# A change to a kernel

A Trainium2 kernel in Tile for eight cores. Each change is traced through the code before it is run; then its result is given, and at the end why.

## The inputs

From the reference program:

~~~python
kernel_name = 'mk_prb_d1_jaxref_r4_c28868'
~~~

The reference program's inputs, by name, type and shape, before any split over the cores:

~~~text
L0_attn_x: bfloat16 [4, 512, 512]
L0_attn_Wq: bfloat16 [512, 512]
L0_attn_bq: bfloat16 [512]
L0_attn_Wk: bfloat16 [512, 512]
L0_attn_bk: bfloat16 [512]
L0_attn_Wv: bfloat16 [512, 512]
L0_attn_bv: bfloat16 [512]
L0_attn_Wo: bfloat16 [512, 512]
L0_attn_bo: bfloat16 [512]
L0_ffn_gate_cp: bfloat16 [8134]
L0_ffn_up_cp: bfloat16 [8134]
L0_ffn_down_cp: bfloat16 [8134]
~~~

## The kernel

This version passes the check below.

~~~python
import numpy as np
import ml_dtypes
import concourse.bass as bass
from concourse import mybir
from concourse.libnrt import ArmIdentity, get_dma_mask_from_physical
BF = mybir.dt.bfloat16
F32 = mybir.dt.float32
I32 = mybir.dt.int32
AF = mybir.ActivationFunctionType
OP = mybir.AluOpType
ET = mybir.EngineType
AX = mybir.AxisListType
NCTRL = 8134
NB, BQ, NTAP = 52, 20, 6
KR = BQ * NTAP
XW = 1024
PADL = 16
SAFE = 60.0
QS = float(1.0 / np.sqrt(32.0))
GROUPS = [list(range(8))]
UNITS = {4: (0, 0, 4), 5: (0, 4, 8), 6: (1, 0, 4), 7: (1, 4, 6), 8: (1, 6, 8)}
NARM = 128
KOFF = [0, 512, 896, 1152]
def input_shard_spec():
    return {
        "L0_attn_x": (("core_b", "hbm"), None, None),
        "L0_attn_Wq": (None, "core_a"),
        "L0_attn_Wk": (None, "core_a"),
        "L0_attn_Wv": (None, "core_a"),
        "L0_attn_Wo": ("core_a", None),
        "L0_attn_bq": ("core_a",),
        "L0_attn_bk": ("core_a",),
        "L0_attn_bv": ("core_a",),
    }
def _xq(ql):
    return (ql // 140) * 139 + ql % 140
def _spline_tables():
    n = 2048 * 512
    t = np.linspace(0.0, NCTRL - 1.0, n, dtype=np.float64)
    i = np.clip(np.floor(t).astype(np.int64), 0, NCTRL - 2)
    f = (t - i).astype(np.float32).astype(np.float64)
    f2, f3 = f * f, f * f * f
    co = np.stack([0.5 * (-f + 2 * f2 - f3), 0.5 * (2 - 5 * f2 + 3 * f3),
                   0.5 * (f + 4 * f2 - 3 * f3), 0.5 * (-f2 + f3)])
    idx = np.stack([np.clip(i + k, 0, NCTRL - 1) for k in (-1, 0, 1, 2)])
    nt = np.zeros((8, BQ, NTAP, NB, 128), np.float64)
    base = []
    ql = np.arange(1024)
    x = _xq(ql)
    pp = np.arange(128)
    for c in range(8):
        s = (1024 * c + ql)[:, None] * 128 + pp[None, :]
        ix = idx[:, s] - x[None, :, None]
        lo = int(ix.min())
        assert ix.max() - lo < NTAP, (c, lo, ix.max())
        base.append(lo)
        for k in range(4):
            np.add.at(nt, (c, (ql % BQ)[:, None], ix[k] - lo, (ql // BQ)[:, None], pp[None, :]), co[k][s])
    assert min(base) + PADL >= 0
    assert max(base) + NTAP + XW <= NCTRL + PADL
    return nt.reshape(8, KR, NB * 128).astype(ml_dtypes.bfloat16), base
SLOPE = 2.0 ** (-0.5 * (np.arange(16) + 1))
def _attn_tables():
    out = np.zeros((8, 128, 40), np.float32)
    for c in range(8):
        half = c // 4
        for g in range(2):
            for qt in range(4):
                for h in range(4):
                    out[c, :, g * 16 + qt * 4 + h] = SLOPE[half * 8 + g * 4 + h] * (384 - 128 * qt)
        out[c, :, 32] = 1.0 / 16 if half else 1.0
        for h in range(4):
            out[c, 32 * h, 36 + h] = 1.0
    return out
def _bf(a):
    return np.asarray(a, np.float32).astype(ml_dtypes.bfloat16)
def _shift_tables():
    out = np.zeros((8, 128, 2, 512), ml_dtypes.bfloat16)
    q = np.arange(512)
    for c in range(8):
        for g in range(2):
            for h in range(4):
                sl = SLOPE[c // 4 * 8 + g * 4 + h]
                hi = _bf(sl)
                lo = _bf(sl - np.float32(hi))
                o = out[c, 32 * h:32 * h + 32, g]
                o[0] = _bf(-sl * (q - 511.0))
                for r in range(1, 16):
                    o[r] = _bf((q % 128) // 8 == r - 1)
                o[16] = o[18] = hi
                o[17] = o[19] = lo
    return out
def _aug_tables():
    out = np.zeros((32, 4, 2, 128), np.float32)
    k = np.arange(128)
    out[0] = 1.0
    for r in range(1, 16):
        out[r, :, 0, :] = np.where(k >= 8 * r, -30000.0, 0.0)
    for kt in range(4):
        out[16:18, kt] = 128.0 * kt - 512.0
        out[18:20, kt] = k + 1.0
    return np.tile(_bf(out), (4, 1, 1, 1))
def _const_tables():
    out = np.zeros((128, 128 + BQ * 2 + 128 + 32), np.float32)
    out[:, 0:128] = np.eye(128)
    for r in range(KR):
        out[r, 128 + r // NTAP] = 1.0
        out[r, 128 + BQ + r // NTAP] = 0.5
    out[:, 168:296] = 1.0
    a = np.arange(128)
    out[:, 296:328] = a[:, None] // 32 == np.arange(32)[None, :] % 4
    return _bf(out)
def kernel(tc, ins, outs):
    nc = tc.nc
    x_d = ins["L0_attn_x"]
    wq_d, wk_d, wv_d, wo_d = (ins["L0_attn_W" + s] for s in "qkvo")
    bq_d, bk_d, bv_d, bo_d = (ins["L0_attn_b" + s] for s in "qkvo")
    cps = [ins["L0_ffn_%s_cp" % s] for s in ("gate", "up", "down")]
    out_d = outs[0].rearrange("b s d -> (b s) d")
    nt_np, base = _spline_tables()
    NTD = nc.inline_tensor(nt_np, name="spline_nt")
    ATD = nc.inline_tensor(_attn_tables(), name="attn_tab")
    STD = nc.inline_tensor(_shift_tables(), name="shift_tab")
    GTD = nc.inline_tensor(_aug_tables(), name="aug_tab")
    CTD = nc.inline_tensor(_const_tables(), name="const_tab")
    for c in range(8):
        assert (c * 65066 + 883) // 64 == base[c] + PADL
    sb = tc.sbuf_pool(name="sb", bufs=1)
    psF = tc.psum_pool(name="psF", bufs=2)
    psC = tc.psum_pool(name="psC", bufs=2)
    dr = tc.tile_pool(name="dr", bufs=1, space=bass.MemoryType.DRAM)
    wk = tc.sbuf_pool(name="wkp", bufs=3)
    with sb as sb, psF as psF, psC as psC, dr as dr, wk as wkp, tc.manual_schedule():
        phase = {}
        def open_banks(bufs):
            if phase:
                phase["cm"].__exit__(None, None, None)
            phase["cm"] = tc.psum_pool(name="psA%d" % len(phase), bufs=bufs)
            phase["pool"] = phase["cm"].__enter__()
            phase[len(phase)] = None
        def bank1(name):
            return phase["pool"].tile([128, 512], F32, name=name, tag="A")
        def bank4(name):
            return phase["pool"].tile([128, 4, 512], F32, name=name, tag="A")
        def bankF(name):
            return psF.tile([128, 512], F32, name=name, tag="F")
        def bankC(name):
            return psC.tile([128, 512], F32, name=name, tag="C")
        cpad = dr.tile([2 * PADL + 3 * NCTRL], BF, name="cpad")
        def cpd(w):
            return dict(out=cpad[PADL + w * NCTRL:PADL + (w + 1) * NCTRL].rearrange("(a b) -> a b", a=14), in_=cps[w][:].rearrange("(a b) -> a b", a=14))
        warm = sb.tile([128, 512], BF, name="warm")
        nc.vector.memset(warm[:], 0.0)
        x_sb = sb.tile([128, 4, 512], BF, name="x_sb")
        xr = x_d[0].rearrange("(t p) f -> p t f", p=128)
        wsb = {}
        for nm_, d in (("q", wq_d), ("k", wk_d), ("v", wv_d)):
            wsb[nm_] = sb.tile([128, 4, 256], BF, name="w" + nm_)
        actw = sb.tile([128, 2], F32, name="actw")
        eps = sb.tile([128, 1], F32, name="eps")
        nc.vector.memset(eps[:], 1e-5)
        for t in range(4):
            (nc.scalar if t % 2 else nc.sync).dma_start(out=x_sb[:, t, :], in_=xr[:, t, :])
        nc.scalar.activation(actw[:, 0:1], warm[:, 0:1], AF.Sqrt)
        for w in range(3):
            nc.gpsimd.dma_start(**cpd(w))
        ends, pads = cpad[0:PADL], cps[0][0:PADL]
        nc.scalar.dma_start(out=bass.AP(tensor=ends.tensor, offset=ends.offset, ap=[[PADL + 3 * NCTRL, 2], [1, PADL]]),
                            in_=bass.AP(tensor=pads.tensor, offset=pads.offset, ap=[[0, 2], [1, PADL]]))
        ct = sb.tile([128, 328], BF, name="ct")
        nc.sync.dma_start(out=ct[:], in_=CTD[:])
        ident, rmask, rmaskh, ones = ct[:, 0:128], ct[0:KR, 128:148], ct[0:KR, 148:168], ct[:, 168:296]
        hsel = ct[:, 296:328]
        pid = nc.sync.partition_id()
        bqk = sb.tile([128, 4], BF, name="bqk")
        nc.gpsimd.dma_start(out=wsb["q"][:], in_=wq_d[:].rearrange("(c p) n -> p c n", p=128))
        cpx = sb.tile([KR, 3, XW], BF, name="cpx")
        off = nc.sync.snap((pid * 65066 + 883) // 64)
        nt = sb.tile([KR, NB, 128], BF, name="nt")
        def ntload(a, b):
            nc.sync.dma_start(out=nt[:, a:b, :].rearrange("p a b -> p (a b)"),
                              in_=NTD[bass.ds(pid, 1), :, a * 128:b * 128].rearrange("a p f -> (a p) f"))
        bvb = sb.tile([128, 256], BF, name="bvb")
        nc.sync.dma_start(out=wsb["k"][:], in_=wk_d[:].rearrange("(c p) n -> p c n", p=128))
        nc.sync.dma_start(out=bqk[:, 0:2], in_=bq_d[:].rearrange("(g p) -> p g", p=128))
        nc.sync.dma_start(out=bqk[:, 2:4], in_=bk_d[:].rearrange("(g p) -> p g", p=128))
        srcw = cpad[bass.ds(off, 2 * NCTRL + XW)]
        for w in range(3):
            nc.sync.dma_start(out=cpx[:, w, :], in_=bass.AP(tensor=srcw.tensor, offset=srcw.offset + w * NCTRL, ap=[[0, BQ], [1, NTAP], [1, XW]]))
        nc.sync.dma_start(out=wsb["v"][:], in_=wv_d[:].rearrange("(c p) n -> p c n", p=128))
        ntload(0, 24)
        nc.sync.dma_start(out=bvb[:], in_=bv_d[:].unsqueeze(0).to_broadcast([128, 256]))
        ntload(24, 40)
        ntload(40, 52)
        at = sb.tile([128, 40], F32, name="at")
        nc.sync.dma_start(out=at[:], in_=ATD[bass.ds(pid, 1), :, :].rearrange("a p f -> (a p) f"))
        nm = sb.tile([128, 2, 512], BF, name="nm")
        nc.sync.dma_start(out=nm[:], in_=STD[bass.ds(pid, 1), :, :, :].rearrange("a p g f -> (a p) g f"))
        aug = sb.tile([128, 4, 2, 128], BF, name="aug")
        nc.sync.dma_start(out=aug[:], in_=GTD[:])
        bob = sb.tile([128, 512], BF, name="bob")
        nc.sync.dma_start(out=bob[:], in_=bo_d[:].unsqueeze(0).to_broadcast([128, 512]))
        wo = sb.tile([128, 2, 512], BF, name="wo")
        nc.sync.dma_start(out=wo[:], in_=wo_d[:].rearrange("(g p) n -> p g n", p=128))
        pidv = nc.vector.partition_id()
        halfv = pidv // 4
        def warmup(n):
            wp = bankC("wp")
            for _ in range(n):
                nc.tensor.matmul(wp[:], lhsT=warm[:, 0:128], rhs=warm[:], start=True, stop=True)
        gu = [sb.tile([128, 2, 2, 4, 128], BF, name="gu%d" % i) for i in range(1, 4)]
        dw = sb.tile([128, 8, 512], BF, name="dw")
        rb = [sb.tile([128, 512], BF, name="rb%d" % i) for i in range(2)]
        ob = [[sb.tile([128, k, 256], BF, name="ob%d%d" % (i, k)) for k in (3, 4)] for i in range(4)]
        warmup(8)
        arms = {a.logical: a for a in (ArmIdentity(k, n=NARM) for k in range(NARM))}
        def mask(a, b):
            return get_dma_mask_from_physical(a.pa.phys, b.pa.phys)
        def bits(m):
            return bin(m).count("1")
        def send(arm, peer, dst, src, sem):
            cc.remote_dma(dst, src, remote_sem=sem, pid=peer.pa.pnc, routing_id=peer.pa.rid, dma_engine_mask=mask(arm, peer))
        bqf = sb.tile([128, 4], F32, name="bqf")
        st = sb.tile([128, 4, 6], F32, name="st")
        mv = sb.tile([128, 4, 2], F32, name="mv")
        ve = sb.tile([128, 4], F32, name="ve")
        rs = sb.tile([128, 4], F32, name="rs")
        xn = sb.tile([128, 4, 512], BF, name="xn")
        xnT = sb.tile([128, 4, 512], BF, name="xnT")
        def stats(t):
            nc.vector.bn_stats(st[:, t, :], x_sb[:, t, :])
        def aggr(t):
            nc.vector.bn_aggr(mv[:, t, :], st[:, t, :])
        def rstd(t):
            nc.scalar.activation(ve[:, t:t + 1], mv[:, t, 1:2], AF.Sqrt, bias=eps[:])
        def recs(t):
            nc.vector.reciprocal(rs[:, t:t + 1], ve[:, t:t + 1])
        def norm(t):
            nc.vector.tensor_scalar(xn[:, t, :], x_sb[:, t, :], mv[:, t, 0:1], rs[:, t:t + 1], op0=OP.subtract, op1=OP.mult)
        def xpose(t):
            tp = psF.tile([128, 4, 128], BF, name="tp", tag="F")
            for c in range(4):
                nc.tensor.transpose(tp[:, c, :], xn[:, t, c * 128:(c + 1) * 128], ident)
            nc.scalar.copy(xnT[:, :, t * 128:(t + 1) * 128], tp[:])
        cc_cm = tc.collective(replica_groups=GROUPS, shared_outs=[t[:] for t in gu + [dw] + rb] + [o[:] for p in ob for o in p], sems=14)
        cc = cc_cm.__enter__()
        wt = sb.tile([128, 512], F32, name="wt")
        nc.gpsimd.iota(wt[:], pattern=[[1, 512]], base=-511, channel_multiplier=0, allow_small_or_imprecise_dtypes=True)
        nc.gpsimd.affine_select(wt[:, 384:512], wt[:, 384:512], pattern=[[-1, 128]], compare_op=OP.is_ge, fill=-3e7, base=0, channel_multiplier=1)
        qT = sb.tile([128, 2, 512], BF, name="qT")
        kT = sb.tile([128, 2, 512], BF, name="kT")
        v = sb.tile([128, 4, 256], BF, name="v")
        R = sb.tile([KR, NB, 3, BQ], BF, name="R")
        wgu = sb.tile([128, 2, 2, 4, 128], BF, name="wgu")
        wd8 = sb.tile([128, 2, 4, 512], BF, name="wd8")
        M = sb.tile([128, 2, 4, 4], F32, name="M")
        Mt = sb.tile([128, 4, 4, 32], BF, name="Mt")
        P = [sb.tile([128, 4, 1280], BF, name="P%d" % g) for g in range(2)]
        ctx = sb.tile([128, 2, 2, 2, 128], BF, name="ctx")
        pq = []
        def qq(t):
            if t == 0:
                pq.extend(bankC("pq") for _ in range(2))
            for g in range(2):
                for c in range(4):
                    nc.tensor.matmul(pq[g][:, t * 128:(t + 1) * 128], lhsT=wsb["q"][:, c, g * 128:(g + 1) * 128], rhs=xnT[:, c, t * 128:(t + 1) * 128],
                                     start=c == 0, stop=c == 3)
            if t == 3:
                for g in range(2):
                    nc.scalar.activation(qT[:, g, :], pq[g][:], AF.Identity, bias=bqf[:, g:g + 1], scale=QS)
        pk = []
        def kk(t):
            if t == 0:
                pk.extend(bank1("pk") for _ in range(2))
            for g in range(2):
                for c in range(4):
                    nc.tensor.matmul(pk[g][:, t * 128:(t + 1) * 128], lhsT=wsb["k"][:, c, g * 128:(g + 1) * 128], rhs=xnT[:, c, t * 128:(t + 1) * 128],
                                     start=c == 0, stop=c == 3)
            if t == 3:
                nc.scalar.activation(kT[:, 0, :], pk[0][:], AF.Identity, bias=bqf[:, 2:3])
                nc.vector.tensor_scalar(kT[:, 1, :], pk[1][:], bqf[:, 3:4], None, op0=OP.add)
        pvs = {}
        def vv(t):
            t2, tt = t // 2, t % 2
            if tt == 0:
                pvs[t2] = bank1("pv")[:].rearrange("p (a b) -> p a b", a=2)
            for c in range(4):
                nc.tensor.matmul(pvs[t2][:, tt, :], lhsT=xnT[:, c, t * 128:(t + 1) * 128], rhs=wsb["v"][:, c, :], start=c == 0, stop=c == 3)
        def vev(t2):
            nc.vector.tensor_tensor(v[:, t2 * 2:t2 * 2 + 2, :], pvs[t2], bvb[:].unsqueeze(1).to_broadcast([128, 2, 256]), op=OP.add)
        def masks(w):
            m = rmaskh if w == 2 else rmask
            i0 = cpx[:, w, 0:973]
            i0 = bass.AP(tensor=i0.tensor, offset=i0.offset, ap=[list(i0.ap[0]), [139, 7], [20, 7], [1, 20]])
            nc.vector.tensor_tensor(R[:, 0:49, w, :].rearrange("p (g b) q -> p g b q", g=7), i0,
                                    m.unsqueeze(1).unsqueeze(1).to_broadcast([KR, 7, 7, BQ]), op=OP.mult)
            nc.vector.tensor_tensor(R[:, 49:51, w, :], cpx[:, w, 973:1013].rearrange("p (b q) -> p b q", b=2),
                                    m.unsqueeze(1).to_broadcast([KR, 2, BQ]), op=OP.mult)
            nc.vector.tensor_tensor(R[:, 51, w, 0:4], cpx[:, w, 1013:1017], m[:, 0:4], op=OP.mult)
        spl = {}
        def spline(bk):
            ps = spl[bk] = bank1("ps")[:, 0:480].rearrange("p (w q) -> p w q", w=3)
            nq = 160 if bk < 6 else 64
            for b8 in range(8):
                b = bk * 8 + b8
                if b >= NB:
                    break
                m = min(BQ, nq - b8 * BQ)
                nc.tensor.matmul(ps[:, :, b8 * BQ:b8 * BQ + m], lhsT=nt[:, b, :], rhs=R[:, b, :, 0:m], start=True, stop=True)
        def splineg(bk, act):
            nq = 160 if bk < 6 else 64
            o0, no = bk * 40, nq // 4
            lo = o0
            while lo < o0 + no:
                hi = min(o0 + no, (lo // 128 + 1) * 128)
                dst, src = wgu[:, lo // 128, :, :, lo % 128:lo % 128 + hi - lo], spl[bk][:, 0:2, (lo - o0) * 4:(hi - o0) * 4].rearrange("p w (o c) -> p w c o", c=4)
                (nc.scalar.copy if act else nc.vector.tensor_copy)(dst, src)
                lo = hi
        def splined(bk, act):
            nq = 160 if bk < 6 else 64
            dst = wd8[:, :, 0, :].rearrange("p h (i o) -> p h i o", i=8)[:, :, :, bk * 10:bk * 10 + nq // 16]
            src = spl[bk][:, 2, 0:nq].rearrange("p (o h i) -> p h i o", h=2, i=8)
            (nc.scalar.copy if act else nc.vector.tensor_copy)(dst, src)
        def smax(g, qt):
            kw = (qt + 1) * 128
            s2 = bank4("s2")
            for h in range(4):
                r = slice(32 * h, 32 * h + 32)
                nc.tensor.matmul(s2[:, h, 0:kw], lhsT=qT[r, g, qt * 128:qt * 128 + 128], rhs=kT[r, g, 0:kw], start=True, stop=True)
            for h in range(4):
                full = wkp.tile([128, 512], F32, name="full")
                nc.vector.scalar_tensor_tensor(full[:, 0:kw], wt[:, 512 - kw:512], float(SLOPE[g * 4 + h]), s2[:, h, 0:kw], op0=OP.mult, op1=OP.add)
                nc.vector.reduce_max(M[:, g, qt, h:h + 1], full[:, 0:kw], axis=AX.X)
        def nmx(g):
            nc.vector.memset(Mt[:], 0.0)
            nc.vector.tensor_tensor(Mt[:, :, :, 0], at[:, g * 16:g * 16 + 16].rearrange("p (a b) -> p a b", a=4), M[:, g], op=OP.subtract)
            tp = phase["pool"].tile([128, 4, 1024], BF, name="tpm", tag="A")[:, :, 0:128]
            for qt in range(4):
                nc.tensor.transpose(tp[:, qt, :], Mt[:, qt].rearrange("p a b -> p (a b)"), ident)
            for h in range(4):
                r = slice(32 * h, 32 * h + 1)
                nc.vector.tensor_copy(nm[r, g, :].rearrange("p (a b) -> p a b", a=4), tp[r])
        def sexp(g, kt):
            n = 512 - kt * 128
            s1 = bank4("s1")
            for h in range(4):
                r = slice(32 * h, 32 * h + 32)
                nc.tensor.matmul(s1[:, h, 0:n], lhsT=kT[r, g, kt * 128:kt * 128 + 128], rhs=qT[r, g, kt * 128:512], start=True, stop=False)
            for h in range(4):
                r = slice(32 * h, 32 * h + 32)
                nc.tensor.matmul(s1[:, h, 0:128], lhsT=aug[r, kt, 0, :], rhs=nm[r, g, kt * 128:kt * 128 + 128], start=False, stop=kt == 3)
            if kt < 3:
                for h in range(4):
                    r = slice(32 * h, 32 * h + 32)
                    nc.tensor.matmul(s1[:, h, 128:n], lhsT=aug[r, kt, 1, :], rhs=nm[r, g, kt * 128 + 128:512], start=False, stop=True)
            nc.scalar.activation(P[g][:, :, KOFF[kt]:KOFF[kt] + n], s1[:, :, 0:n], AF.Exp)
            dg = P[g][:, :, KOFF[kt]:KOFF[kt] + 128]
            nc.gpsimd.affine_select(dg, dg, pattern=[[0, 4], [1, 128]], compare_op=OP.is_ge, fill=0.0, base=0, channel_multiplier=-1)
        pcl = {}
        def av(g, kt):
            n = 512 - kt * 128
            if kt == 0:
                pcl[g] = (bankC("pc"), bankC("pl"))
            pc, pl = pcl[g]
            for h in range(4):
                r = slice(32 * h, 32 * h + 32)
                nc.tensor.matmul(pc[r, kt * 128:512], lhsT=v[:, kt, (g * 4 + h) * 32:(g * 4 + h) * 32 + 32], rhs=P[g][:, h, KOFF[kt]:KOFF[kt] + n],
                                 start=kt == 0, stop=kt == 3)
            for h in range(4):
                r = slice(32 * h, 32 * h + 32)
                nc.tensor.matmul(pl[r, kt * 128:512], lhsT=ones[:, 0:32], rhs=P[g][:, h, KOFF[kt]:KOFF[kt] + n], start=kt == 0, stop=kt == 3)
        rds = {}
        def recip(g):
            dt_ = sb.tile([128, 16, 32], F32, name="dt%d" % g)
            nc.vector.transpose(dt_[:].rearrange("p a b -> p (a b)"), pcl[g][1][:])
            rds[g] = dt_
        def recip2(g):
            dt_ = rds[g]
            rf = sb.tile([128, 16], F32, name="rf%d" % g)
            rds[g] = sb.tile([128, 512], F32, name="rd%d" % g)
            nc.vector.reciprocal(rf[:], dt_[:, :, 0])
            nc.vector.tensor_copy(dt_[:], rf[:].unsqueeze(2).to_broadcast([128, 16, 32]))
            nc.vector.transpose(rds[g][:], dt_[:].rearrange("p a b -> p (a b)"))
        def ctxo(g, half):
            po = halfv if half else 1 - halfv
            c = slice(half * 256, half * 256 + 256)
            nc.vector.tensor_tensor(ctx[:, g, :, bass.ds(po, 1), :].rearrange("p s a t -> p s (a t)"), pcl[g][0][:, c].rearrange("p (s t) -> p s t", s=2),
                                    rds[g][:, c].rearrange("p (s t) -> p s t", s=2), op=OP.mult)
        sq = sb.tile([128, 2, 2, 512], BF, name="sq")
        def square(eng, w, g):
            eng.tensor_tensor(sq[:, w, g, :], (qT, kT)[w][:, g, :], (qT, kT)[w][:, g, :], op=OP.mult)
        def norms():
            pn = bankC("pn")
            for i in range(4):
                w, g = i // 2, i % 2
                nc.tensor.matmul(pn[32 * i:32 * i + 32, :], lhsT=hsel, rhs=sq[:, w, g, :], start=True, stop=True)
            return pn
        def nmax(pn):
            mx = sb.tile([128, 1], BF, name="mx")
            nc.vector.reduce_max(mx[:], pn[:], axis=AX.X)
            return mx
        fq = {}
        def flag(pn, mx):
            nc.tensor.matmul(pn[0:1, 0:128], lhsT=mx[:], rhs=ident, start=True, stop=True)
            fq["row"] = sb.tile([1, 128], F32, name="row")
            nc.vector.tensor_copy(fq["row"][:], pn[0:1, 0:128])
        def flag2():
            bnd = sb.tile([1, 1], F32, name="bnd")
            jk = sb.tile([1, 64], F32, name="jk")
            row = fq["row"]
            nc.vector.tensor_tensor_reduce(out=jk[:], in0=row[:, 0:64], in1=row[:, 64:128], scale=1.0, scalar=0.0, op0=OP.mult, op1=OP.max, accum_out=bnd[:])
            fl = sb.tile([1, 1], I32, name="fl")
            nc.vector.tensor_scalar(fl[:], bnd[:], SAFE * SAFE, None, op0=OP.is_gt)
            return fl
        def true_max(fl):
            unsafe = nc.values_load(fl[0:1, 0:1], engines=(ET.PE, ET.DVE))
            with tc.If(unsafe == 1, preferred_fallthrough_block=False):
                for g in range(2):
                    for qt in range(4):
                        smax(g, qt)
                    nmx(g)
        def sendgu():
            for arm in tc.SwitchCoreId([ET.Pool], n=NARM):
                for i in range(1, 4):
                    peer = arms[arm.logical ^ i]
                    send(arm, peer, gu[i - 1][:], wgu[:], cc.sems[i - 1])
                for i in range(1, 4):
                    cc.wait_inc(cc.sems[i - 1], bits(mask(arms[arm.logical ^ i], arm)), acquire=[gu[i - 1][:]])
        v8 = wd8[:].rearrange("p h d (u v f) -> p h d u v f", u=2, v=2)
        def spread(d):
            if d == 1:
                for e in range(2):
                    nc.gpsimd.tensor_copy(v8[:, :, 1, :, e], v8[:, :, 0, :, 1 - e])
            else:
                for e in range(2):
                    nc.gpsimd.tensor_copy(v8[:, :, d, e], v8[:, :, d - 2, 1 - e])
        def senddw():
            inc = cc.remote_dma_broadcast_einops(dw[:], wd8[:].rearrange("p a b f -> p (a b) f"), remote_sem=cc.sems[3], rearrange="R p S f -> S p R f")
            cc.wait_inc(cc.sems[3], inc, acquire=[dw[:]])
        it_sb = sb.tile([128, 2, 8, 2, 128], BF, name="it_sb")
        xo = sb.tile([128, 4, 2, 2, 128], BF, name="xo")
        xb = sb.tile([128, 2, 512], F32, name="xb")
        its = {}
        def ffn(i, w, post=True):
            if i < 4:
                ks, rhs = range(2 * i, 2 * i + 2), xo[:, :, 0].rearrange("p c a b -> p c (a b)")
            else:
                po, a, b = UNITS[i]
                ks, rhs = range(a, b), xo[:, :, 1, po]
            n = 256 if i < 4 else 128
            pt = psC.tile([128, len(ks), n], F32, name="pgu", tag="C") if i >= 7 and w == 1 else psF.tile([128, len(ks), n], F32, name="pgu", tag="F")
            for j, k in enumerate(ks):
                for c in range(4):
                    nc.tensor.matmul(pt[:, j, :], lhsT=(gu[k // 2 - 1] if k > 1 else wgu)[:, k % 2, w, c, :],
                                     rhs=rhs[:, c], start=c == 0, stop=c == 3)
            if post:
                ffnpost(i, w, pt)
            return pt
        def ffnpost(i, w, pt):
            if i < 4:
                ks, dst, n = range(2 * i, 2 * i + 2), it_sb[:, 0, 2 * i:2 * i + 2].rearrange("p k a b -> p k (a b)"), 256
            else:
                po, a, b = UNITS[i]
                ks, dst, n = range(a, b), it_sb[:, 1, a:b, po], 128
            if w == 0:
                th = wkp.tile([128, len(ks), n], F32, name="th")
                nc.scalar.activation(th[:], pt[:], AF.Tanh, scale=0.5)
                sg = wkp.tile([128, len(ks), n], BF, name="sg")
                nc.vector.scalar_tensor_tensor(sg[:], th[:], 1.0, pt[:], op0=OP.add, op1=OP.mult)
                its[i] = sg
            else:
                nc.vector.tensor_tensor(dst, its[i][:], pt[:], op=OP.mult)
        part = sb.tile([128, 2, 512], BF, name="part")
        mine = [sb.tile([128, 512], BF, name="mine%d" % i) for i in range(2)]
        accs = {}
        def oproj(st_, po, lo=0, hi=512, start=False, stop=False):
            if start:
                accs[st_, po, lo] = bank1("acc")[:, 0:hi - lo]
            for g in range(2):
                nc.tensor.matmul(accs[st_, po, lo], lhsT=ctx[:, g, st_, po, :], rhs=wo[:, g, lo:hi], start=start and g == 0, stop=stop and g == 1)
        def down(st_, po, lo=0, hi=512, ks=range(8), start=False, stop=False):
            if start:
                accs[st_, po, lo] = bank1("acc")[:, 0:hi - lo]
            for k in ks:
                nc.tensor.matmul(accs[st_, po, lo], lhsT=it_sb[:, st_, k, po, :], rhs=dw[:, lo // 64:hi // 64, k * 64:(k + 1) * 64],
                                 start=start and k == ks[0], stop=stop and k == ks[-1])
        def pcopy(st_):
            nc.scalar.copy(part[:, st_, :], accs[st_, 0, 0])
        def addpart(st_):
            nc.vector.tensor_tensor(xb[:, st_, :], xb[:, st_, :], rb[st_][:], op=OP.add)
        def final(st_, lo, hi):
            nc.vector.tensor_tensor(mine[st_][:, lo:hi], accs[st_, 1, lo], xb[:, st_, lo:hi], op=OP.add)
        def exchange(parts, halves=()):
            for arm in tc.SwitchCoreId([ET.Pool], n=NARM):
                r = arm.logical % 8
                root, peer = arms[arm.logical - r], arms[arm.logical ^ 4]
                for n, s_, lo, hi in parts if r else ():
                    far = r // 4
                    send(arm, root, ob[n][far][:, r - (4 if far else 1), :], mine[s_][:, lo:hi], cc.sems[6 + 2 * n + far])
                for s_ in halves:
                    send(arm, peer, rb[s_][:], part[:, s_, :], cc.sems[4 + s_])
                for s_ in halves:
                    cc.wait_inc(cc.sems[4 + s_], bits(mask(peer, arm)), acquire=[rb[s_][:]])
                if r == 0:
                    for n, s_, lo, hi in parts:
                        for far, ks in ((0, range(1, 4)), (1, range(4, 8))):
                            cc.wait_inc(cc.sems[6 + 2 * n + far], sum(bits(mask(arms[arm.logical + k], root)) for k in ks), acquire=[ob[n][far][:]])
        def store(parts):
            with tc.If(pid == 0):
                for n, st_, lo, hi in parts:
                    dst = out_d.rearrange("(r t p) f -> p r t f", r=8, t=2)[:, :, st_, lo:hi]
                    nc.sync.dma_start(out=dst[:, 0], in_=mine[st_][:, lo:hi])
                for n, st_, lo, hi in parts:
                    dst = out_d.rearrange("(r t p) f -> p r t f", r=8, t=2)[:, :, st_, lo:hi]
                    nc.sync.dma_start(out=dst[:, 2:8:2], in_=ob[n][0][:])
                    nc.sync.dma_start(out=dst[:, 1:8:2], in_=ob[n][1][:])
        def xos(half):
            po = halfv if half else 1 - halfv
            nc.vector.tensor_copy(xo[:, :, :, bass.ds(po, 1), :].rearrange("p c s a t -> p c s (a t)"), xnT[:, :, half * 256:half * 256 + 256].rearrange("p c (s t) -> p c s t", s=2))
        def xbias():
            nc.vector.tensor_tensor(xb[:], x_sb[:, bass.ds(halfv * 2, 2), :], bob[:].unsqueeze(1).to_broadcast([128, 2, 512]), op=OP.add)
        open_banks(4)
        stats(0)
        aggr(0)
        rstd(0)
        stats(1)
        aggr(1)
        rstd(1)
        recs(0)
        norm(0)
        xpose(0)
        stats(2)
        aggr(2)
        recs(1)
        norm(1)
        rstd(2)
        xpose(1)
        stats(3)
        aggr(3)
        recs(2)
        norm(2)
        rstd(3)
        qq(0)
        qq(1)
        recs(3)
        norm(3)
        xpose(2)
        nc.vector.tensor_scalar(bqf[:, 0:2], bqk[:, 0:2], QS, None, op0=OP.mult)
        nc.vector.tensor_copy(bqf[:, 2:4], bqk[:, 2:4])
        kk(0)
        xpose(3)
        kk(1)
        xos(0)
        for w in range(3):
            masks(w)
        qq(2)
        qq(3)
        square(nc.gpsimd, 0, 1)
        nc.gpsimd.tensor_scalar(wt[:], wt[:], at[:, 32:33], None, op0=OP.mult)
        xos(1)
        square(nc.vector, 0, 0)
        kk(2)
        kk(3)
        square(nc.vector, 1, 0)
        square(nc.vector, 1, 1)
        nc.scalar.activation(actw[:, 1:2], warm[:, 0:1], AF.Exp)
        for t in range(4):
            vv(t)
        vev(0)
        pn = norms()
        mx = nmax(pn)
        vev(1)
        for bk in range(3):
            spline(bk)
        flag(pn, mx)
        fl = flag2()
        splineg(0, True)
        splined(0, True)
        splineg(1, False)
        splined(1, False)
        splineg(2, True)
        splined(2, True)
        for bk in (3, 4):
            spline(bk)
        splineg(3, False)
        splined(3, False)
        splineg(4, True)
        for bk in (5, 6):
            spline(bk)
        splineg(5, False)
        splineg(6, True)
        sendgu()
        splined(5, False)
        splined(4, True)
        splined(6, True)
        p0 = [ffn(0, w, post=False) for w in range(2)]
        open_banks(1)
        true_max(fl)
        spread(1)
        spread(2)
        for w in range(2):
            ffnpost(0, w, p0[w])
        sexp(0, 0)
        spread(3)
        sexp(0, 1)
        av(0, 0)
        ffn(1, 0)
        sexp(0, 2)
        av(0, 1)
        ffn(1, 1)
        sexp(0, 3)
        senddw()
        av(0, 2)
        ffn(4, 0)
        sexp(1, 0)
        av(0, 3)
        recip(0)
        ffn(4, 1)
        recip2(0)
        ffn(6, 0)
        ctxo(0, 0)
        ctxo(0, 1)
        sexp(1, 1)
        ffn(6, 1)
        ffn(2, 0)
        sexp(1, 2)
        av(1, 0)
        ffn(2, 1)
        sexp(1, 3)
        av(1, 1)
        ffn(3, 0)
        av(1, 2)
        av(1, 3)
        recip(1)
        ffn(3, 1)
        recip2(1)
        ffn(5, 0)
        ctxo(1, 0)
        ctxo(1, 1)
        ffn(5, 1)
        xbias()
        open_banks(4)
        for st_ in range(2):
            down(st_, 0, start=True)
            oproj(st_, 0, stop=True)
            pcopy(st_)
        exchange([], (0, 1))
        addpart(0)
        for lo, hi in ((0, 256), (256, 512)):
            oproj(0, 1, lo, hi, start=True)
            down(0, 1, lo, hi, stop=True)
            final(0, lo, hi)
        early = [(0, 0, 0, 256), (1, 0, 256, 512)]
        exchange(early)
        store(early)
        addpart(1)
        ffn(7, 0)
        ffn(7, 1)
        ffn(8, 0)
        ffn(8, 1)
        oproj(1, 1, 0, 256, start=True)
        down(1, 1, 0, 256, range(8), stop=True)
        oproj(1, 1, 256, 512, start=True)
        down(1, 1, 256, 512, range(8), stop=True)
        final(1, 0, 256)
        final(1, 256, 512)
        last = [(2, 1, 0, 256), (3, 1, 256, 512)]
        exchange(last)
        store(last)
        phase["cm"].__exit__(None, None, None)
        cc_cm.__exit__(None, None, None)
~~~

## The check

Each version is built for the chip and then run in the instruction-level simulator with its race detector on. The run must end, and the outputs must be finite and agree with the reference within bounds. A version can fail by a data race, a semaphore race, a deadlock, NaN or inf, wrong values, a read of memory that it has not written, or a refusal by the build. The simulator fills memory that was never written with NaN and refuses most reads of bytes that still belong to an earlier tile. Tile gives a tile its slot at its first write; tiles of one tag take their slots in the order in which the code first writes them, while other ready work may be reordered; a deadlock over slots is found when the kernel is built.

## Change 1, to the kernel above

~~~diff
--- before.py
+++ after.py
@@ -187,10 +187,11 @@
         srcw = cpad[bass.ds(off, 2 * NCTRL + XW)]
         for w in range(3):
             nc.sync.dma_start(out=cpx[:, w, :], in_=bass.AP(tensor=srcw.tensor, offset=srcw.offset + w * NCTRL, ap=[[0, BQ], [1, NTAP], [1, XW]]))
+        ntload(0, 16)
         nc.sync.dma_start(out=wsb["v"][:], in_=wv_d[:].rearrange("(c p) n -> p c n", p=128))
-        ntload(0, 24)
+        ntload(16, 32)
         nc.sync.dma_start(out=bvb[:], in_=bv_d[:].unsqueeze(0).to_broadcast([128, 256]))
-        ntload(24, 40)
+        ntload(32, 40)
         ntload(40, 52)
         at = sb.tile([128, 40], F32, name="at")
         nc.sync.dma_start(out=at[:], in_=ATD[bass.ds(pid, 1), :, :].rearrange("a p f -> (a p) f"))
@@ -241,7 +242,7 @@
             tp = psF.tile([128, 4, 128], BF, name="tp", tag="F")
             for c in range(4):
                 nc.tensor.transpose(tp[:, c, :], xn[:, t, c * 128:(c + 1) * 128], ident)
-            nc.scalar.copy(xnT[:, :, t * 128:(t + 1) * 128], tp[:])
+            (nc.vector.tensor_copy if t == 2 else nc.scalar.copy)(xnT[:, :, t * 128:(t + 1) * 128], tp[:])
         cc_cm = tc.collective(replica_groups=GROUPS, shared_outs=[t[:] for t in gu + [dw] + rb] + [o[:] for p in ob for o in p], sems=14)
         cc = cc_cm.__enter__()
         wt = sb.tile([128, 512], F32, name="wt")
@@ -283,7 +284,7 @@
         def vv(t):
             t2, tt = t // 2, t % 2
             if tt == 0:
-                pvs[t2] = bank1("pv")[:].rearrange("p (a b) -> p a b", a=2)
+                pvs[t2] = bankC("pv")[:].rearrange("p (a b) -> p a b", a=2)
             for c in range(4):
                 nc.tensor.matmul(pvs[t2][:, tt, :], lhsT=xnT[:, c, t * 128:(t + 1) * 128], rhs=wsb["v"][:, c, :], start=c == 0, stop=c == 3)
         def vev(t2):
@@ -299,7 +300,7 @@
             nc.vector.tensor_tensor(R[:, 51, w, 0:4], cpx[:, w, 1013:1017], m[:, 0:4], op=OP.mult)
         spl = {}
         def spline(bk):
-            ps = spl[bk] = bank1("ps")[:, 0:480].rearrange("p (w q) -> p w q", w=3)
+            ps = spl[bk] = (bankC if bk == 5 else bank1)("ps")[:, 0:480].rearrange("p (w q) -> p w q", w=3)
             nq = 160 if bk < 6 else 64
             for b8 in range(8):
                 b = bk * 8 + b8
@@ -544,97 +545,100 @@
         qq(1)
         recs(3)
         norm(3)
+        nc.scalar.activation(actw[:, 1:2], warm[:, 0:1], AF.Exp)
         xpose(2)
         nc.vector.tensor_scalar(bqf[:, 0:2], bqk[:, 0:2], QS, None, op0=OP.mult)
         nc.vector.tensor_copy(bqf[:, 2:4], bqk[:, 2:4])
         kk(0)
         xpose(3)
         kk(1)
-        xos(0)
         for w in range(3):
             masks(w)
         qq(2)
         qq(3)
         square(nc.gpsimd, 0, 1)
-        nc.gpsimd.tensor_scalar(wt[:], wt[:], at[:, 32:33], None, op0=OP.mult)
-        xos(1)
+        xos(0)
         square(nc.vector, 0, 0)
         kk(2)
         kk(3)
         square(nc.vector, 1, 0)
         square(nc.vector, 1, 1)
-        nc.scalar.activation(actw[:, 1:2], warm[:, 0:1], AF.Exp)
-        for t in range(4):
-            vv(t)
+        for bk in range(2):
+            spline(bk)
+        splineg(0, True)
+        splined(0, True)
+        vv(0)
+        vv(1)
         vev(0)
+        splineg(1, True)
+        splined(1, True)
+        for bk in (2, 3):
+            spline(bk)
+        splineg(2, True)
         pn = norms()
         mx = nmax(pn)
+        vv(2)
+        vv(3)
+        flag(pn, mx)
+        splineg(3, False)
+        splined(2, True)
+        splined(3, True)
+        fl = flag2()
+        for bk in (4, 6):
+            spline(bk)
         vev(1)
-        for bk in range(3):
-            spline(bk)
-        flag(pn, mx)
-        fl = flag2()
-        splineg(0, True)
-        splined(0, True)
-        splineg(1, False)
-        splined(1, False)
-        splineg(2, True)
-        splined(2, True)
-        for bk in (3, 4):
-            spline(bk)
-        splineg(3, False)
-        splined(3, False)
+        spline(5)
         splineg(4, True)
-        for bk in (5, 6):
-            spline(bk)
-        splineg(5, False)
-        splineg(6, True)
+        splineg(6, False)
+        splineg(5, True)
         sendgu()
-        splined(5, False)
-        splined(4, True)
+        nc.gpsimd.tensor_scalar(wt[:], wt[:], at[:, 32:33], None, op0=OP.mult)
+        splined(4, False)
         splined(6, True)
-        p0 = [ffn(0, w, post=False) for w in range(2)]
+        splined(5, True)
+        p0 = ffn(0, 0, post=False)
         open_banks(1)
         true_max(fl)
+        ffnpost(0, 0, p0)
+        xos(1)
         spread(1)
         spread(2)
-        for w in range(2):
-            ffnpost(0, w, p0[w])
         sexp(0, 0)
         spread(3)
+        ffn(0, 1)
+        ffn(1, 0)
         sexp(0, 1)
         av(0, 0)
-        ffn(1, 0)
+        ffn(1, 1)
         sexp(0, 2)
         av(0, 1)
-        ffn(1, 1)
+        ffn(4, 0)
         sexp(0, 3)
         senddw()
         av(0, 2)
-        ffn(4, 0)
+        ffn(4, 1)
         sexp(1, 0)
         av(0, 3)
         recip(0)
-        ffn(4, 1)
+        ffn(6, 0)
         recip2(0)
-        ffn(6, 0)
         ctxo(0, 0)
         ctxo(0, 1)
+        ffn(6, 1)
         sexp(1, 1)
-        ffn(6, 1)
         ffn(2, 0)
+        ffn(2, 1)
         sexp(1, 2)
         av(1, 0)
-        ffn(2, 1)
+        ffn(3, 0)
         sexp(1, 3)
         av(1, 1)
-        ffn(3, 0)
+        ffn(3, 1)
         av(1, 2)
         av(1, 3)
         recip(1)
-        ffn(3, 1)
+        ffn(5, 0)
         recip2(1)
-        ffn(5, 0)
         ctxo(1, 0)
         ctxo(1, 1)
         ffn(5, 1)
~~~

### Trace

**Step 1. Hunks in order.**
- Spline-table loads: `ntload(0, 16)` now comes before the `wsb["v"]` load, then `ntload(16, 32)`, `ntload(32, 40)`, `ntload(40, 52)`. Touches `nt` on the sync queue.
- `xpose(2)`: the evacuation of `tp` (tag F) into `xnT` goes to VectorE.
- `vv`: `pv` moves from tag A to tag C.
- `spline(5)`: `ps` moves from tag A to tag C.
- Main sequence: the Exp warm-up is earlier. `xos(0)` is later, and `xos(1)` is much later. The spline, `vv`, `norms` and `flag` calls are interleaved, with spline order 0,1,2,3,4,6,5. The `wt` scaling now follows `sendgu()`. Only `ffn(0, 0)` runs before `open_banks(1)`, with its post after `true_max`. `ffn(0, 1)` and later units are shifted against `sexp`/`av`.

**Step 2. `nt` coverage.** The pieces are 0–16, 16–32, 32–40 and 40–52, so 52 blocks are covered with no gap or overlap. `spline(0)` reads b = 0..7, `spline(3)` reads 24..31, and `spline(6)` reads 48..51. Each lies inside a loaded piece. The slice `NTD[..., a * 128:b * 128]` has the width of `nt[:, a:b, :]` flattened. Closed.

**Step 3. `xpose(2)` on VectorE.** The source is PSUM bf16 `[128, 4, 128]` and the destination is SBUF bf16. The Trainium skill's PSUM page lets VectorE read PSUM at any dtype, and there is one PSUM input. The operand is legal. The tile `tp` has this one reader, so its slot is released by it.

**Step 4. Tag C, two slots.** First writes in code order are wp, pq0, pq1, pv0 (`vv(0)`), pn, pv1 (`vv(2)`), ps5, then pc/pl, and last the `pgu` tiles of `ffn(7, 1)` and `ffn(8, 1)`.
- pq0 and pq1 end at the two `qT` activations in `qq(3)`, before `vv(0)`.
- pv0 takes one slot and pn the other. Does pv1 need pn's slot while `flag(pn, mx)` is still to come? pv0's last reader is `vev(0)`, called before `norms()`, so one slot is free for pv1 while pn lives on.
- ps5 needs pn or pv1. `flag` copies `row` out of pn before `spline(5)`, and `vev(1)` stands directly before it. Both are free.
- pc/pl for g=0 need ps5 gone. `splineg(5, True)` and `splined(5, True)` precede `av(0, 0)`.

No cycle arises.

**Step 5. Tag A, four slots.** First writes are pk0, pk1, ps0, ps1, ps2, ps3, ps4, ps6.
- ps0 and ps1 take the two spare slots.
- ps2 and ps3 need pk0 and pk1, which are read in `kk(3)`, earlier.
- ps4 needs ps0. `splineg(0)` and `splined(0)` are earlier.
- ps6 needs ps1. `splineg(1)` and `splined(1)` are earlier.

At `open_banks(1)` the readers of ps2, ps3, ps4 and ps6 have all been written: `splined(2)`, `splined(3)`, `splined(4, False)`, `splined(6, True)`. Closed.

**Step 6. `wgu` and `wd8` before they are sent.** `sendgu()` reads all of `wgu`. `splineg` has run for 0, 1, 2, 3, 4, 6 and 5 by then, which covers output columns 0–255. `spread(1)` reads `wd8[:, :, 0, :]` after all seven `splined` calls. `senddw()` follows `spread(3)`. Complete.

**Step 7. `xo` with the late `xos(1)`.** The writer is:
`po = halfv if half else 1 - halfv`
`nc.vector.tensor_copy(xo[:, :, :, bass.ds(po, 1), :]...`
`xo` is `[128, 4, 2, 2, 128]` with dimensions p, c, s, po, t. `xos(0)` fills only po = 1 − halfv, for both s. `xos(1)` fills only po = halfv.

On core 0, halfv = 0. `xos(0)` writes `xo[:, :, :, 1, :]`, and `xo[:, :, :, 0, :]` waits for `xos(1)`. On core 4, halfv = 1, and the roles swap.

The question is which po values `ffn(0, 0, post=False)` reads. For i = 0 the branch `if i < 4:` gives
`rhs = xo[:, :, 0].rearrange("p c a b -> p c (a b)")`.
The index 0 fixes s. The dimension a is po and stays whole, so n = 256 columns covers po = 0 and po = 1. The first matmul, j = 0, k = 0, c = 0, takes `rhs[:, 0]`, 256 columns. On core 0, columns 0–127 are po = 0. The middle trip (k = 0, c = 3) and the last (k = 1, c = 3) read the same two halves of other c.

The new order is `p0 = ffn(0, 0, post=False)`, `open_banks(1)`, `true_max(fl)`, `ffnpost(0, 0, p0)`, `xos(1)`. The matmuls are traced before `xos(1)`, so dependency tracking makes `xos(1)` wait for them as a write after a read. It does not make the matmuls wait for `xos(1)`.

Could another writer supply that half? `xo` appears only in its `sb.tile` line, in `ffn`, and in `xos`. No memset covers it. The pool `sb` has `bufs=1` and the name is unique, so the bytes are not shown to be inherited from another tile. In the earlier order, both `xos` calls preceded `ffn(0, ...)`.

So 128 of the 256 moving columns of every matmul in `ffn(0, 0)` are never-written SBUF, on all eight cores and on every schedule.

**Step 8. Could the build refuse this first?** `xo` has an earlier write through a run-time index, `bass.ds(po, 1)`, so the tile is not wholly unwritten and its slot exists. The printed lines show no build check that would know which half was missed. The simulator meets it: those bytes hold NaN, and `pt` columns 0–127 (core 0) become NaN. They would then pass into `th`, `sg`, `it_sb` and, through `down`, into the output.

**Step 9. Remaining places.**
- The `wt` scaling after `sendgu()` is still ahead of `smax`, its only reader, which sits inside `true_max`. It does not touch `nmx`.
- `square(nc.gpsimd, 0, 1)` comes after `qT` is written, and all four squares come before `norms()`.
- `ffn(0, 1)` comes after `xos(1)` and reads a complete `xo`. It multiplies by `its[0]`, which is set in `ffnpost(0, 0, p0)`.
- `sg` has three buffers, and each pair w = 0, w = 1 is adjacent in the new order, except (0, 1), which comes before `ffn(1, 0)`. No slot stalls there.
- `ffn(4, ...)` and `ffn(6, ...)` use s = 1 and follow `xos(1)`.
- The Exp warm-up writes only `actw[:, 1:2]`.

**Step 10. Weighing.** Slots, banks, semaphores and operands hold as traced. The one fault is certain: `ffn(0, 0)` reads the half of `xo` that `xos(1)` writes only later. The first event is a read of memory never written, and NaN in PSUM is its immediate consequence. The forecast is a failure by that read, with a report of NaN on the way as the nearest alternative.

Verdict before the run: it reads memory that it has not written, or goes out of bounds (chance of passing: 3 in 100).

### Result

The version read memory that it had not written, or went out of bounds.

~~~text
concourse.bass_interp.WorkerFailure: Worker process crashed during simulation: 1 (exit code 1), 2 (exit code 1), 3 (exit code 1), 4 (exit code 1), 5 (exit code 1), 6 (exit code 1), 7 (exit code 1), 8 (exit code 1)
Worker 1 raised RuntimeError: Attempt to read data for sbuf tensor xo_213 (id: 58) accessed memory that's partially uninitialized
(The other workers' errors are in this exception's `raised`, and on stderr.)
~~~

## Trying a fix

Step 7 found this fault. The message's `xo_213` is the tile `xo`, "partially uninitialized" because `xos(0)` wrote only one po half before `ffn(0, 0, post=False)` read both. Workers 1 to 8 are the eight cores. The repair calls `xos(1)` before that first read.

~~~diff
--- before.py
+++ after.py
@@ -597,9 +597,9 @@
         splined(6, True)
         splined(5, True)
+        xos(1)
         p0 = ffn(0, 0, post=False)
         open_banks(1)
         true_max(fl)
         ffnpost(0, 0, p0)
-        xos(1)
         spread(1)
         spread(2)
~~~

Both halves of `xo` are now written before any `ffn` call, and the copy reads only `xnT`, complete since `xpose(3)`. No tile is added, so slots and banks stay as steps 4 and 5 count them. VectorE copies `xo` before the branch in `true_max`, which waits on nothing from `ffn(0, 0)`, so no cycle forms. The remaining risk is a second fault in the reordered section that the crash hid. Chance of passing: 90 in 100.

The patched version passed the check.

The run confirms that `xos(1)` ahead of `p0 = ffn(0, 0, post=False)` suffices and that the crash hid no second fault that the check finds; the patched version was not run on a chip. The patch cures the fault. It gives up one part of the change, the delay of `xos(1)` until after `true_max(fl)`; the copy still comes later than in the kernel above. No other reader of `xo` needs mending.

## Why change 1 failed

A read is ordered only after writes that stand before it in the code; a write that comes later can only wait for the read. A reader that keeps `po` whole therefore needs the writers of both halves first. The rule comes from how dependencies are traced, and the two calls of `xos`, both ahead of every `ffn`, protected these lines before the change.

A chip would be harmed too: the missing half would hold whatever SBUF contained, `ffnpost` would carry it through `its[0]` into `it_sb`, and `down` into the output. That follows from the code; not run on a chip.

The trace in hindsight. Step 7 decided it: it followed `rhs` to both values of `po` and found `xos(1)` as the other half's writer. Step 8's doubt about an earlier refusal by the build is settled, since simulation was reached. Its statement that `pt` columns "become NaN", repeated in step 10 as the "immediate consequence", did not come about: the simulator raised at the read and the run ended there. The pass of the patched version bears out what steps 4 and 5 say of the slots.

Step 9 is false in one place. It says "each pair w = 0, w = 1 is adjacent in the new order, except (0, 1)". Recounted, `ffn(1, 0)` and `ffn(1, 1)` are parted by `sexp(0, 1)` and `av(0, 0)`, and the pairs of units 4, 6, 3 and 5 are parted likewise; of the moved units only `ffn(2, 0)` and `ffn(2, 1)` stand together. Its conclusion that three `sg` buffers suffice still holds, because each `its[i]` is used before the next unit's w = 0 post.

To carry over. When a change delays one of the writes that fill parts of a tile, through a run-time index or not, check which parts the slice of each reader now ahead of it covers, and require the writer of every covered part to come before that reader in the code.
